# A change to a kernel

A Trainium2 kernel in raw Bass. Each change is traced through the code before it is run; then its result is given, and at the end why.

## The inputs

From the reference program:

~~~python
kernel_name = 'mk_decoder_preln_d2_seqx_r4_87e854'
~~~

The reference program's inputs, by name, type and shape:

~~~text
x: float32 [16, 256, 256]
ctx_1024: float32 [16, 256, 256]
fside_BxSxS2_0: float32 [16, 256, 256]
mask_BxS2_if1: int32 [16, 256]
L0_attn_q: float32 [256]
L0_attn_k: float32 [256]
L0_attn_log_decay: float32 [16]
L0_attn_norm_weight: float32 [256]
L0_attn_o_w: float32 [256, 256]
L0_xattn_Wq: float32 [256, 256]
L0_xattn_bq: float32 [256]
L0_xattn_Wk: float32 [256, 256]
L0_xattn_bk: float32 [256]
L0_xattn_Wv: float32 [256, 256]
L0_xattn_bv: float32 [256]
L0_xattn_Wo: float32 [256, 256]
L0_xattn_bo: float32 [256]
L0_ffn_gate_w: float32 [8, 256]
L0_ffn_w1: float32 [8, 256, 1024]
L0_ffn_b1: float32 [8, 1024]
L0_ffn_w2: float32 [8, 1024, 256]
L0_ffn_b2: float32 [8, 256]
L1_attn_ln1_g: float32 [256]
L1_attn_ln1_b: float32 [256]
L1_attn_ln2_g: float32 [256]
L1_attn_ln2_b: float32 [256]
L1_attn_time_decay: float32 [256]
L1_attn_time_first: float32 [256]
L1_attn_time_mix_k: float32 [256]
L1_attn_time_mix_v: float32 [256]
L1_attn_time_mix_r: float32 [256]
L1_attn_att_Wk: float32 [256, 256]
L1_attn_att_Wv: float32 [256, 256]
L1_attn_att_Wr: float32 [256, 256]
L1_attn_att_Wo: float32 [256, 256]
L1_attn_cm_k: float32 [256]
L1_attn_cm_r: float32 [256]
L1_attn_ffn_Wk: float32 [1024, 256]
L1_attn_ffn_Wr: float32 [256, 256]
L1_attn_ffn_Wv: float32 [256, 1024]
L1_xattn_Wq: float32 [256, 256]
L1_xattn_bq: float32 [256]
L1_xattn_Wk: float32 [256, 256]
L1_xattn_bk: float32 [256]
L1_xattn_Wv: float32 [256, 256]
L1_xattn_bv: float32 [256]
L1_xattn_Wo: float32 [256, 256]
L1_xattn_bo: float32 [256]
L1_xattn_lambda_bias: float32 []
L1_ffn_weight: float32 [256, 256]
L1_ffn_bias: float32 [256]
~~~

## The kernel

This version passes the check below. Parts that the changes do not touch are left out, as marked.

~~~python
from contextlib import ExitStack
import concourse.bass as bass
from concourse import mybir
F32 = mybir.dt.float32
BF16 = mybir.dt.bfloat16
F16 = mybir.dt.float16
FP8 = mybir.dt.float8e4
I32 = mybir.dt.int32
U32 = mybir.dt.uint32
ALU = mybir.AluOpType
ACT = mybir.ActivationFunctionType
AX = mybir.AxisListType
# ... lines 13 to 20 left out
DC = D // P
# ... lines 22 to 25 left out
HEAD = 1
class Chain:
    def __init__(self, eng, sem):
        self.eng, self.sem, self.n = eng, sem, 0
    def done(self, ins):
        self.n += 1
        return ins.then_inc(self.sem, 1)
    def wait(self):
        self.eng.wait_ge(self.sem, self.n)
    def close(self):
        self.wait()
        self.eng.sem_clear(self.sem)
        self.n = 0
def wait_alone(eng, stood, *waits):
    for sem, n in waits:
        eng.wait_ge(sem, n + HEAD)
    eng.sem_inc(stood, 1)
# ... lines 43 to 59 left out
def layer_norm_stats(dve, chain, src, stats, aggr, measured):
    for t in range(TB):
        chain.done(dve.bn_stats(stats[:, t, :], src(t)))
    chain.wait()
    for t in range(TB):
        last = dve.bn_aggr(aggr[:, t, :], stats[:, t, :])
    last.then_inc(measured, 1)
def inverse_root(pool, out, in_, scale, add, minus_half, summed, ready, turn, stood):
    pool.tensor_scalar(out, in_, scale, add, ALU.mult, ALU.add).then_inc(summed, 1)
    wait_alone(pool, stood, (summed, turn + 1))
    pool.tensor_tensor(out, out, minus_half, ALU.pow).then_inc(ready, 1)
def layer_norm_apply(dve, src, out, aggr, rstd, normed):
    for t in range(TB):
        last = dve.tensor_scalar(out(t), src(t), aggr[:, t, 0:1], rstd[:, t:t + 1], ALU.subtract, ALU.mult)
# ... lines 74 to 79 left out
    after = 1 if ahead == 1 else 3
# ... lines 81 to 88 left out
def has_next(b, ahead=1):
    return not isinstance(b, int) or b + ahead < B
# ... lines 91 to 125 left out
def decay_attention(nc, ins, X, x):
    with Phase(nc, "dec") as ph:
# ... lines 128 to 163 left out
        stood_p = ph.own("stood_p")
# ... lines 165 to 181 left out
        def _(pool):
# ... lines 183 to 193 left out
            def norm_root(n):
                wait_alone(pool, stood_p, (measured, n + 1))
                inverse_root(pool, rstd[:, :], aggr[:, :, 1], 1.0, LN_EPS, minus_half[:, :], var_eps, rstd_ready, n, stood_p)
# ... lines 197 to 199 left out
            for b, h, s in turns(pool, ahead=3):
                wait_alone(pool, stood_p, (sum_sq_ready, b + 1))
                inverse_root(pool, rms[:, :], sum_sq[:, :], 1.0 / D, 1e-6, minus_half[:, :], mean_eps, rms_ready, b, stood_p)
# ... lines 203 to 278 left out
        def _(dve):
            dve.wait_ge(loaded, 16 * n_loads)
            dve.tensor_tensor(qk[:, :], q_col[:, :], k_col[:, :], ALU.mult).then_inc(qk_ready, 1)
# ... lines 282 to 284 left out
            chain.wait()
# ... lines 286 to 294 left out
            def scan(n, s):
                dve.wait_ge(v_ready, n + 1 + HEAD)
                for c in range(DC):
                    last = dve.tensor_tensor_scan(o[:, s, c, :], lam[:, c:c + 1].broadcast_to([P, S]),
                                                  v[:, s, c, :], 0.0, ALU.mult, ALU.add)
# ... lines 300 to 309 left out
            for b, h, s in turns(dve, ahead=3):
# ... lines 311 to 319 left out
                for t in range(TB):
                    last = dve.scalar_tensor_tensor(tile_of(X, b, t), p_y[s][:, t * D:(t + 1) * D], rms[:, t:t + 1],
                                                    tile_of(X, b, t), ALU.mult, ALU.add)
# ... lines 323 to 325 left out
PAIRS = H // 2
UNITS = TB * PAIRS
# ... lines 328 to 331 left out
def cross_attention(nc, ins, X, layer, causal):
    low = causal
    DT = BF16 if low else F32
    name = f"L{layer}_xattn_"
    with Phase(nc, f"xa{layer}") as ph:
        ident = ph.sb("ident", [P, P], F32)
        ident_d = ph.sb("ident_d", [P, P], DT) if low else ident
# ... lines 339 to 341 left out
        cols_d = ph.sb("cols_d", [P, 2, DC])
        rows = ph.sb("rows", [P, 2, D])
        rows_d = ph.sb("rows_d", [P, 2, D], DT) if low else rows
        side = ph.sb("side", [P, 2, 4])
        parity = ph.sb("parity", [P, 2])
# ... lines 347 to 353 left out
        ctx_d = ph.sb("ctx_d", [P, TB, D], DT) if low else None
# ... lines 355 to 360 left out
        q_r = ph.sb("q_r", [P, DC, S], DT) if low else None
        q_f = ph.sb("q_f", [P, DC, S], DT) if low else None
        k_r = ph.sb("k_r", [P, DC, S], DT) if low else None
        v_r = ph.sb("v_r", [P, TB, D], DT) if low else None
        v_f = ph.sb("v_f", [P, TB, D], DT) if low else None
# ... lines 366 to 376 left out
        y_r = ph.sb("y_r", [P, TB, D], DT) if low else None
        y_f = ph.sb("y_f", [P, TB, D], DT if low else F32)
        p_a = [ph.ps(f"p_a{i}") for i in range(2)]
        p_ad = [a[:, :].bitcast(BF16)[:, 0:512] if low else a for a in p_a]
# ... lines 381 to 383 left out
        names = ("loaded_w loaded_c ident_ready turned freed consts cast ones_set "
                 "measured var_eps rstd_ready normed turned_x x_ready c_ready k_proj k_read q_proj q_read v_proj v_read "
                 "q_ready k_ready v_ready off_ready neg_ready scored shifted exped p_turned p_copied_a p_copied_v pv sums_read sums_turned "
                 "o_ready turned_o oT_ready y_ready y_read y_biased added chain_v chain_a chain_p stood_v stood_p").split()
        (loaded_w, loaded_c, ident_ready, turned, freed, consts, cast, ones_set,
         measured, var_eps, rstd_ready, normed, turned_x, x_ready, c_ready, k_proj, k_read, q_proj, q_read, v_proj, v_read,
         q_ready, k_ready, v_ready, off_ready, neg_ready, scored, shifted, exped, p_turned, p_copied_a, p_copied_v, pv, sums_read, sums_turned,
         o_ready, turned_o, oT_ready, y_ready, y_read, y_biased, added, chain_v, chain_a, chain_p, stood_v, stood_p) = (
            ph.own(n) if n.startswith(OWN) else ph.sem(n) for n in names)
        if not low:
            k_read, q_read, v_read, y_read = k_ready, q_ready, v_ready, y_biased
# ... lines 395 to 397 left out
        TURN, SUM = 2, 4
        AT_NORM, AT_X, AT_O, AT_K, AT_Y, AT_Q, AT_V = 1, 4, 7, 8, 9, 11, 13
        def keys(t):
            return (t + 1) * P if causal else S
        def live(b, m):
            return m >= 0 or not at(b, 0)
        def at(b, n):
            return isinstance(b, int) and b == n
        def has_before(b):
            return not at(b, 0)
        def tile_done(b, n):
            if n % PAIRS or not live(b, n - 1) or (at(b, B) and n > 0):
                return None
            return TB * b + n // PAIRS
        def has_next(b):
            return not isinstance(b, int) or b < B - 1
        @block.sync
        def _(sp):
            def load(b, h, s):
                sp.dma_start(ctx[:, s, :, :], ins["ctx_1024"][bass.ds(b, 1), :, :].rearrange("a (t p) d -> p (a t) d", p=P)).then_inc(ctx_in[s], 16)
                if causal:
                    sp.dma_start(raw[:, s, :], ins["mask_BxS2_if1"][bass.ds(b, 1), :].rearrange("a k -> (a k)").partition_broadcast(P)).then_inc(raw_in[s], 16)
                else:
                    sp.dma_start(raw[:, s, :, :], ins["fside_BxSxS2_0"][bass.ds(b, 1), :, :].rearrange("a (t p) k -> p (a t) k", p=P)).then_inc(raw_in[s], 16)
            load(0, 0, 0)
            for n, m in enumerate(("Wq", "Wk", "Wv", "Wo")):
                sp.dma_start(w_nat[:, n, :, :], ins[name + m].rearrange("(c p) d -> p c d", p=P)).then_inc(loaded_w, 16)
            with nc.allow_non_contiguous_dma(reason="vectors of 256 numbers"):
                for n, m in enumerate(("bq", "bk")):
                    sp.dma_start(cols[:, n, :], columns(ins[name + m])).then_inc(loaded_c, 16)
                for n, m in enumerate(("bv", "bo")):
                    sp.dma_start(rows[:, n, :], ins[name + m].partition_broadcast(P)).then_inc(loaded_c, 16)
                if not causal:
                    sp.dma_start(lam_b[:, :], ins["L1_xattn_lambda_bias"].partition_broadcast(P)).then_inc(loaded_c, 16)
            for b, h, s in turns(sp):
                if has_next(b):
                    if has_before(b):
                        sp.wait_ge(cast if low else turned_x, b + HEAD)
                        sp.wait_ge(neg_ready, b + HEAD)
                    load(b + 1, h + s, 1 - s)
        n_cols = 4 if causal else 5
        @block.gpsimd
        def _(pool):
            make_identity(pool, ident[:, :], ident_ready)
            chain = Chain(pool, chain_p)
            pool.wait_ge(ident_ready, 2 + HEAD)
            if low:
                chain.done(pool.tensor_copy(ident_d[:, :], ident[:, :]))
            chain.done(pool.memset(minus_half[:, :], -0.5))
            chain.done(pool.memset(v[:, :, :, :, :], 1.0))
            chain.done(pool.memset(side[:, :, :], -1.0 / DH ** 0.5))
            chain.wait()
            for n in range(2):
                chain.done(pool.affine_select(out=side[:, n, :], in_=side[:, n, :], compare_op=ALU.is_ge, fill=0.0,
                                              base=-DH * n, pattern=[[-2 * DH, 4]], channel_multiplier=1))
            chain.wait()
            for n in range(2):
                chain.done(pool.affine_select(out=side[:, n, :], in_=side[:, n, :], compare_op=ALU.is_ge, fill=0.0,
                                              base=DH * n + DH - 1, pattern=[[2 * DH, 4]], channel_multiplier=-1))
            chain.wait()
            pool.sem_inc(ones_set, 1)
            def prepare(b, h, s):
                if low:
                    pool.wait_ge(ctx_in[s], 16 * h + 16)
                    wait_alone(pool, stood_p, (turned_x, b))
                    pool.tensor_copy(ctx_d[:, :, :], ctx[:, s, :, :]).then_inc(cast, 1)
                wait_alone(pool, stood_p, (measured, b + 1))
                inverse_root(pool, rstd[:, :], aggr[:, :, 1], 1.0, LN_EPS, minus_half[:, :], var_eps, rstd_ready, b, stood_p)
                pool.wait_ge(raw_in[s], 16 * h + 16)
                if not isinstance(b, int) or b >= 2:
                    pool.wait_ge(shifted, UNITS * (b - 1) + HEAD)
                pool.sem_inc(stood_p, 1)
                if causal:
                    pool.tensor_scalar(key_off[:, s, :], raw[:, s, :], 0.0, OFF, ALU.is_le, ALU.mult).then_inc(off_ready, 1)
                    wait_alone(pool, stood_p, (off_ready, b + 1))
                    for t in range(TB):
                        last = pool.affine_select(out=neg[:, s, t, :], in_=key_off[:, s, :], compare_op=ALU.is_ge,
                                                  fill=OFF, base=t * P, pattern=[[-1, S]], channel_multiplier=1)
                    last.then_inc(neg_ready, 1)
                else:
# ... lines 478 to 495 stand in the diff
                    wait_alone(pool, stood_p, (pv, UNITS * (b - 1)))
                for t in range(TB):
                    chain.done(pool.tensor_tensor(v_f[:, t, :], v_r[:, t, :], rows_d[:, 0, :], ALU.add))
                chain.wait()
                pool.tensor_copy(v[:, s, :, :, 0:DH], v_f[:, :, :].rearrange("p t (h r) -> p t h r", r=DH)).then_inc(v_ready, 1)
            def add(b):
                wait_alone(pool, stood_p, (y_biased, b + 1))
                pool.tensor_tensor(X[:, bass.ds(TB * b, TB), :], y_f[:, :, :], X[:, bass.ds(TB * b, TB), :], ALU.add).then_inc(added, 1)
# ... lines 504 to 510 stand in the diff
                if has_next(b):
                    prepare(b + 1, h + s, 1 - s)
# ... lines 513 to 519 stand in the diff
            return (p_copied_a, (m + 1) // 2) if m % 2 else (p_copied_v, m // 2 + 1)
        @block.tensor
        def _(pe):
            def turn(bank, tiles, done):
                for c in range(DC):
                    for t in range(TB):
                        last = pe.transpose(bank[:, c * S + t * P:c * S + (t + 1) * P], tiles(t)[:, c * P:(c + 1) * P], ident_d[:, :])
                if done is not None:
                    last.then_inc(done, 1)
            def project(bank, n, src, done):
                for oc in range(DC):
                    for ic in range(DC):
                        last = pe.matmul(bank[:, oc * S:(oc + 1) * S], w[:, n, ic, oc * P:(oc + 1) * P],
                                         src[:, ic, :], start=(ic == 0), stop=(ic == DC - 1))
                last.then_inc(done, 1)
            def project_rows(bank, src, n, done):
                for t in range(TB):
                    for ic in range(DC):
                        last = pe.matmul(bank[:, t * D:(t + 1) * D], src[:, ic, t * P:(t + 1) * P], w[:, n, ic, :],
                                         start=(ic == 0), stop=(ic == DC - 1))
                last.then_inc(done, 1)
            def turn_inputs(b, h, s):
                pe.wait_ge(normed, b + 1 + HEAD)
                if low:
                    pe.wait_ge(cast, b + 1 + HEAD)
                else:
                    pe.wait_ge(ctx_in[s], 16 * h + 16)
                if not at(b, 0):
                    pe.wait_ge(v_read, b + HEAD)
                    pe.wait_ge(q_read, b + HEAD)
                turn(p_ad[0], lambda t: xn[:, t, :], None)
                turn(p_ad[1], lambda t: ctx_d[:, t, :] if low else ctx[:, s, t, :], turned_x)
            def project_keys(b):
                pe.wait_ge(c_ready, b + 1 + HEAD)
                project(p_a[1], 1, cT, k_proj)
            def project_queries(b):
                pe.wait_ge(x_ready, b + 1 + HEAD)
                pe.wait_ge(k_read, b + 1 + HEAD)
                project(p_a[1], 0, xT, q_proj)
            def project_values(b):
                if not at(b, 0) and not at(b, 1):
                    pe.wait_ge(y_read, b - 1 + HEAD)
                project_rows(p_a[0], cT, 2, v_proj)
            def scores(b, s, n):
                t, j = divmod(n, PAIRS)
                if n == 0:
                    pe.wait_ge(q_ready, b + 1 + HEAD)
                    pe.wait_ge(k_ready, b + 1 + HEAD)
                if live(b, n - 2):
                    pe.wait_ge(shifted, UNITS * b + n - 1 + HEAD)
                for e in range(2):
                    h = 2 * j + e
                    c, r = h // 8, 32 * (h % 8 // 2)
                    last = pe.matmul(p_s[n % 2][:, e * S:e * S + keys(t)], q[r:r + 32, s, e, c, t * P:(t + 1) * P],
                                     k[r:r + 32, s, c, 0:keys(t)], start=True, stop=True)
                last.then_inc(scored, 1)
            def turn_unit(b, m):
                t = m % UNITS // PAIRS
                pe.wait_ge(exped, UNITS * b + m + 1 + HEAD)
                if live(b, m - 2):
                    former, count = copied(m - 2)
                    pe.wait_ge(former, UNITS // 2 * b + count + HEAD)
                for e in range(2):
                    for kt in range(keys(t) // P):
                        last = pe.transpose(p_p[m % 2][:, (e * TB + kt) * P:(e * TB + kt + 1) * P],
                                            pr[:, m % RB, e, kt * P:(kt + 1) * P], ident[:, :])
                last.then_inc(p_turned, 1)
            def sum_unit(b, s, m):
                t, j = divmod(m % UNITS, PAIRS)
                nk = keys(t) // P
                own, count = copied(m)
                pe.wait_ge(own, UNITS // 2 * b + count + HEAD)
                if j == 0:
                    if t == 0:
                        pe.wait_ge(v_ready, b + 1 + HEAD)
                    if not at(b, 0):
                        pe.wait_ge(o_ready, TB * (b - 1) + t + 1 + HEAD)
                for e in range(2):
                    h = 2 * j + e
                    for kt in range(nk):
# ... lines 600 to 609 left out
            if not low:
# ... lines 611 to 613 left out
            pe.wait_ge(freed, (1 if low else 4) + HEAD)
# ... lines 615 to 619 left out
            for b, h, s in turns(pe, drain=True):
                for n in range(UNITS):
                    if at(b, B) and n > AT_Y:
                        break
                    if not at(b, B):
                        scores(b, s, n)
                    if live(b, n - TURN) and (not at(b, B) or n < TURN):
                        turn_unit(b, n - TURN)
                    if live(b, n - SUM) and (not at(b, B) or n < SUM):
                        sum_unit(b, s if n >= SUM else 1 - s, n - SUM)
                    done = tile_done(b, n - SUM - 1)
                    if done is not None:
                        turn_sums((n - SUM - 2) % UNITS // PAIRS, done)
# ... lines 633 to 644 left out
                    if n == AT_Q and has_next(b):
# ... lines 646 to 648 left out
        def turned_unit(m):
            nk = keys(m % UNITS // PAIRS) // P
            return prT[:, m % RB, :, 0:nk, :], p_p[m % 2][:, :].rearrange("p (e k q) -> p e k q", e=2, k=TB)[:, :, 0:nk, :]
        @block.scalar
        def _(act):
            def read_x(b):
                act.wait_ge(turned_x, b + 1 + HEAD)
                if not at(b, 0):
                    act.wait_ge(q_proj, b + HEAD)
                act.activation(flat(xT[:, :, :]), p_ad[0][:, :], ACT.Copy).then_inc(x_ready, 1)
            def read_keys(b):
                act.wait_ge(k_proj, b + 1 + HEAD)
                if not at(b, 0):
                    act.wait_ge(k_ready, b + HEAD)
                act.activation(flat(k_r[:, :, :]), p_a[1][:, :], ACT.Copy).then_inc(k_read, 1)
            def read_queries(b, s):
                act.wait_ge(q_proj, b + 1 + HEAD)
                if low:
                    if not at(b, 0):
                        act.wait_ge(q_ready, b + HEAD)
                    act.activation(flat(q_r[:, :, :]), p_a[1][:, :], ACT.Copy).then_inc(q_read, 1)
                else:
                    if not at(b, 0):
                        act.wait_ge(scored, UNITS * (b - 1) + HEAD)
                    for e in range(2):
                        for c in range(DC):
                            last = act.activation(q[:, s, e, c, :], p_a[1][:, c * S:(c + 1) * S], ACT.Identity,
                                                  bias=q_bias[:, c, e:e + 1], scale=parity[:, e:e + 1])
                    last.then_inc(q_ready, 1)
            def read_values(b):
                act.wait_ge(v_proj, b + 1 + HEAD)
                if not at(b, 0):
                    act.wait_ge(v_ready, b + HEAD)
                act.activation(flat(v_r[:, :, :]), p_a[0][:, :], ACT.Copy).then_inc(v_read, 1)
            act.wait_ge(loaded_w, 64)
            if low:
                act.activation(w[:, :, :, :], w_nat[:, :, :, :], ACT.Copy).then_inc(freed, 1)
            else:
                evacuate_blocks(act, [flat(w[:, n, :, :]) for n in range(4)], p_a, turned, freed)
            act.wait_ge(consts, 1 + HEAD)
            read_x(0)
            if low:
                read_keys(0)
            read_queries(0, 0)
            if low:
                read_values(0)
            for b, h, s in turns(act, drain=True):
                for n in range(UNITS):
                    if at(b, B) and n > AT_Y:
                        break
                    if not at(b, B):
                        t = n // PAIRS
                        act.wait_ge(shifted, UNITS * b + n + 1 + HEAD)
                        if live(b, n - RB):
                            act.wait_ge(p_turned, UNITS * b + n - RB + 1 + HEAD)
                        for e in range(2):
                            last = act.activation(pr[:, n % RB, e, 0:keys(t)], sc[:, n % RB, e, 0:keys(t)], ACT.Exp,
                                                  bias=nmax[:, n % RB, e:e + 1], scale=-1.0)
                        last.then_inc(exped, 1)
                    m = n - TURN
                    if m % 2 == 1 and live(b, m) and (not at(b, B) or n < TURN):
                        act.wait_ge(p_turned, UNITS * b + m + 1 + HEAD)
                        if live(b, m - RB):
                            act.wait_ge(pv, UNITS * b + m - RB + 1 + HEAD)
                        act.activation(*turned_unit(m), ACT.Copy).then_inc(p_copied_a, 1)
                    done = tile_done(b, n - SUM)
                    if done is not None:
                        act.wait_ge(pv, UNITS * b + n - SUM + HEAD)
                        if not (at(b, 0)):
                            act.wait_ge(sums_turned, done - 1 + HEAD)
                        act.activation(flat(sums[:, :, :]), p_o[(n - SUM - 1) % UNITS // PAIRS][:, :], ACT.Copy).then_inc(sums_read, 1)
                    if n == AT_X and has_next(b):
                        read_x(b + 1)
                    if n == AT_O and has_before(b):
                        act.wait_ge(turned_o, b + HEAD)
                        if not at(b, 1):
                            act.wait_ge(y_ready, b - 1 + HEAD)
                        act.activation(flat(oT[:, :, :]), p_ad[0][:, :], ACT.Copy).then_inc(oT_ready, 1)
                    if n == AT_K and has_next(b) and low:
                        read_keys(b + 1)
                    if n == AT_Y and has_before(b) and low:
                        act.wait_ge(y_ready, b + HEAD)
                        if not at(b, 1):
                            act.wait_ge(y_biased, b - 1 + HEAD)
                        act.activation(flat(y_r[:, :, :]), p_a[0][:, :], ACT.Copy).then_inc(y_read, 1)
                    if n == AT_Q and has_next(b):
                        read_queries(b + 1, 1 - s)
                    if n == AT_V and has_next(b) and low:
                        read_values(b + 1)
        @block.vector
        def _(dve):
            chain = Chain(dve, chain_v)
            def measure(b):
                layer_norm_stats(dve, chain, lambda t: tile_of(X, b, t), stats, aggr, measured)
            def norm(b):
                dve.wait_ge(rstd_ready, b + 1 + HEAD)
                if not at(b, 0):
                    dve.wait_ge(turned_x, b + HEAD)
                layer_norm_apply(dve, lambda t: tile_of(X, b, t), lambda t: xn[:, t, :], aggr, rstd, normed)
            def read_context(b):
                dve.wait_ge(turned_x, b + 1 + HEAD)
                if not at(b, 0):
                    dve.wait_ge(v_proj, b + HEAD)
                dve.tensor_copy(flat(cT[:, :, :]), p_ad[1][:, :]).then_inc(c_ready, 1)
            def finish_keys(b, s):
                dve.wait_ge(k_read if low else k_proj, b + 1 + HEAD)
                if not at(b, 0):
                    dve.wait_ge(scored, UNITS * (b - 1) + HEAD)
                for c in range(DC):
                    last = dve.tensor_scalar(k[:, s, c, :], k_r[:, c, :] if low else p_a[1][:, c * S:(c + 1) * S],
                                             cols_d[:, 1, c:c + 1], None, ALU.add)
# ... lines 760 to 765 stand in the diff
                    dve.wait_ge(pv, UNITS * (b - 1) + HEAD)
                for t in range(TB):
                    last = dve.tensor_tensor(v[:, s, t, :, 0:DH], p_a[0][:, t * D:(t + 1) * D].rearrange("p (h r) -> p h r", r=DH),
                                             rows[:, 0, :].rearrange("p (h r) -> p h r", r=DH), ALU.add)
                last.then_inc(v_ready, 1)
            dve.wait_ge(loaded_c, 16 * n_cols)
            dve.wait_ge(ones_set, 1 + HEAD)
            chain.done(dve.tensor_reduce(parity[:, :], side[:, :, :], AX.X, ALU.add))
            if low:
                chain.done(dve.tensor_copy(rows_d[:, :, :], rows[:, :, :]))
                chain.done(dve.tensor_copy(q_r[:, 0, 0:2 * DC], flat(cols[:, :, :])))
                chain.wait()
                chain.done(dve.tensor_copy(flat(cols_d[:, :, :]), q_r[:, 0, 0:2 * DC]))
            else:
                chain.wait()
                for e in range(2):
                    chain.done(dve.tensor_scalar(q_bias[:, :, e], cols[:, 0, :], parity[:, e:e + 1], None, ALU.mult))
                chain.done(dve.tensor_copy(cols_d[:, :, :], cols[:, :, :]))
                chain.done(dve.tensor_scalar(lam_b[:, :], lam_b[:, :], -1.0, None, ALU.mult))
            chain.wait()
            dve.sem_inc(consts, 1)
            measure(0)
# ... lines 788 to 794 stand in the diff
                for n in range(UNITS):
                    if at(b, B) and n > AT_Y + 1:
                        break
                    if not at(b, B):
                        t = n // PAIRS
                        if n == 0:
                            dve.wait_ge(neg_ready, b + 1 + HEAD)
                            dve.sem_inc(stood_v, 1)
                        if live(b, n - RB):
                            wait_alone(dve, stood_v, (scored, UNITS * b + n + 1), (exped, UNITS * b + n - RB + 1))
                        else:
                            dve.wait_ge(scored, UNITS * b + n + 1 + HEAD)
                        for e in range(2):
                            last = dve.tensor_tensor_reduce(
                                out=sc[:, n % RB, e, 0:keys(t)], in0=p_s[n % 2][:, e * S:e * S + keys(t)],
                                in1=neg[:, s, t, 0:keys(t)], scale=1.0, scalar=3e38, op0=ALU.add, op1=ALU.min,
                                accum_out=nmax[:, n % RB, e:e + 1])
                        last.then_inc(shifted, 1)
                    m = n - TURN
                    if m % 2 == 0 and live(b, m) and (not at(b, B) or n < TURN):
                        dve.wait_ge(p_turned, UNITS * b + m + 1 + HEAD)
                        if live(b, m - RB):
                            dve.wait_ge(pv, UNITS * b + m - RB + 1 + HEAD)
                        dve.tensor_copy(*turned_unit(m)).then_inc(p_copied_v, 1)
                    m = n - SUM - 2
                    done = tile_done(b, m)
                    if done is not None:
                        t = (m - 1) % UNITS // PAIRS
                        dve.wait_ge(sums_turned, done + HEAD)
                        heads = p_o[t][:, 0:H * VW].rearrange("p (h r) -> p h r", r=VW)
                        chain.done(dve.reciprocal(inv[:, t, :], heads[:, :, DH]))
                        chain.wait()
                        if m > 0 and not at(b, 0) and not at(b, 1):
                            dve.wait_ge(turned_o, b - 1 + HEAD)
                        dve.tensor_tensor(o[:, t, :].rearrange("p (h r) -> p h r", r=DH), heads[:, :, 0:DH],
                                          inv[:, t, :].unsqueeze(2).broadcast_to([P, H, DH]), ALU.mult).then_inc(o_ready, 1)
                    if n == AT_NORM and has_next(b):
                        measure(b + 1)
                    if n == AT_NORM + 1 and has_next(b):
                        norm(b + 1)
                    if n == AT_X and has_next(b):
                        read_context(b + 1)
                    if n == AT_K + 1 and has_next(b):
                        finish_keys(b + 1, 1 - s)
                    if n == AT_Y + 1 and has_before(b):
                        dve.wait_ge(y_read if low else y_ready, b + HEAD)
                        y_src = flat(y_r[:, :, :]) if low else p_a[0][:, :]
                        if not at(b, 1):
                            dve.wait_ge(added, b - 1 + HEAD)
                        for t in range(TB):
                            last = dve.tensor_tensor(y_f[:, t, :], y_src[:, t * D:(t + 1) * D], rows_d[:, 1, :], ALU.add)
                        last.then_inc(y_biased, 1)
                    if n == AT_V + 1 and has_next(b) and not low:
                        finish_values(b + 1, 1 - s)
                chain.close()
            dve.wait_ge(added, B + HEAD)
G = 256
TG = G // P
NG = 2 * B * S // G + E - 1
RING = 3
GR = 8
def experts_ffn(nc, ins, X):
    rows_in = nc.dram_tensor("moe_rows_in", (NG * G, D), F32, kind="Internal").ap()
    rows_out = nc.dram_tensor("moe_rows_out", (NG * G, D), F32, kind="Internal").ap()
    with Phase(nc, "moe") as ph:
        ident = ph.sb("ident", [P, P])
        below = ph.sb("below", [P, P])
        ones = ph.sb("ones", [P, P])
        zeros = ph.sb("zeros", [P, D])
        minus_half = ph.sb("minus_half", [P, TB])
        gate = ph.sb("gate", [E, D])
        gateT = ph.sb("gateT", [P, DC, E])
        b1_nat = ph.sb("b1_nat", [E * HC, P])
        b1 = ph.sb("b1", [P, E * HC])
        b2 = ph.sb("b2", [P, E, D])
        stats = ph.sb("stats", [P, TB, 6])
        aggr = ph.sb("aggr", [P, TB, 2])
        rstd = ph.sb("rstd", [P, TB])
        XN = ph.sb("XN", [P, NT, D])
        XN_s = [ph.sb(f"XN_s{i}", [P, TB, D]) for i in range(2)]
        xT = ph.sb("xT", [P, 2, DC, S])
        lg = ph.sb("lg", [P, NT, E])
        falling = ph.sb("falling", [P, E])
        ramp_i = ph.sb("ramp_i", [P, NG], I32)
        ramp = ph.sb("ramp", [P, NG])
        steps = ph.sb("steps", [P, B])
        best = ph.sb("best", [P, 2, NT])
        pick = ph.sb("pick", [P, 2, NT, E])
        cand = ph.sb("cand", [P, NT, E])
        cmax = ph.sb("cmax", [P, NT])
        lg2 = ph.sb("lg2", [P, NT, E])
        probs = ph.sb("probs", [P, NT, E])
        zsum = ph.sb("zsum", [P, NT])
        gap = ph.sb("gap", [P, NT])
        wsum = ph.sb("wsum", [P, NT])
        wt = ph.sb("wt", [P, 2, NT])
        both = ph.sb("both", [P, NT, E])
        before = ph.sb("before", [P, NT, E])
        total = ph.sb("total", [P, NT, E])
        upto = ph.sb("upto", [P, NT, E])
        over = ph.sb("over", [P, E, B])
        ngroups = ph.sb("ngroups", [P, E])
        gend = ph.sb("gend", [P, E])
        gstart = ph.sb("gstart", [P, E])
        passed = ph.sb("passed", [P, NG, E - 1])
        owner = ph.sb("owner", [P, NG])
        owner_i = ph.sb("owner_i", [P, NG], I32)
        place = ph.sb("place", [P, 2, NT])
        place_i = ph.sb("place_i", [P, 2, NT], U32)
        w1 = ph.sb("w1", [P, RING, DC, HID])
        w2 = ph.sb("w2", [P, RING, HC, D])
        gx = ph.sb("gx", [P, RING, TG, D])
        gT = ph.sb("gT", [P, RING, DC, G])
        hT = ph.sb("hT", [P, HC, G])
        gy = ph.sb("gy", [P, RING, TG, D])
        got = ph.sb("got", [P, GR, D])
        p_t = ph.ps("p_t")
        p_c = ph.ps("p_c")
        p_h = [ph.ps(f"p_h{i}") for i in range(3)]
        p_y = ph.ps("p_y")
        names = ("loaded zeroed ident_ready set_up turned freed measured var_eps rstd_ready normed noted turned_x xT_ready logits lg_read "
                 "gap_ready exp_ready both_ready counted routed scattered gT_turned gT_ready hidden gelu_ready y_ready gy_ready stored "
                 "combined chain_v chain_p stood_p").split()
        s_ = {n: ph.own(n) if n.startswith(OWN) else ph.sem(n) for n in names}
        fed = [ph.own(f"fed{i}") for i in range(RING)]
        kept = [ph.sem(f"kept{i}") for i in range(RING)]
        gathered = [ph.own(f"gathered{i}") for i in range(GR)]
        block = ph.block()
        def groups(eng):
            for r in range(RING):
                yield 0, r, r
            with eng.Fori(0, NG // RING - 2) as i:
                for r in range(RING):
                    yield i + 1, RING * (i + 1) + r, r
            for r in range(RING):
# ... lines 930 to 961 left out
        def _(pool):
# ... lines 963 to 968 left out
            chain.wait()
# ... lines 970 to 972 left out
            chain.wait()
            chain.done(pool.tensor_scalar(falling[:, :], ramp[:, 0:E], -1.0, float(E), ALU.mult, ALU.add))
            chain.done(pool.tensor_scalar(steps[:, :], ramp[:, 0:B], float(G), None, ALU.mult))
            chain.wait()
            pool.sem_inc(s_["set_up"], 1)
            for b in range(2):
                wait_alone(pool, s_["stood_p"], (s_["measured"], b + 1))
                inverse_root(pool, rstd[:, :], aggr[:, :, 1], 1.0, LN_EPS, minus_half[:, :], s_["var_eps"], s_["rstd_ready"], b, s_["stood_p"])
            for b, h, s in turns(pool, ahead=2):
                if has_next(b, 2):
                    wait_alone(pool, s_["stood_p"], (s_["measured"], b + 3))
                    inverse_root(pool, rstd[:, :], aggr[:, :, 1], 1.0, LN_EPS, minus_half[:, :], s_["var_eps"], s_["rstd_ready"], b + 2, s_["stood_p"])
# ... lines 985 to 1103 left out
        def _(dve):
            chain = Chain(dve, s_["chain_v"])
            def step(ins_):
                chain.done(ins_)
                chain.wait()
# ... lines 1109 to 1135 left out
            for k, src in ((0, lg), (1, lg2)):
                step(dve.tensor_reduce(best[:, k, :], src[:, :, :], AX.X, ALU.max))
                step(dve.tensor_tensor(cand[:, :, :], src[:, :, :], by_tile(best[:, k, :]), ALU.is_equal))
                step(dve.tensor_tensor(cand[:, :, :], cand[:, :, :], by_expert(falling[:, :]), ALU.mult))
                step(dve.tensor_reduce(cmax[:, :], cand[:, :, :], AX.X, ALU.max))
                step(dve.tensor_tensor(pick[:, k, :, :], cand[:, :, :], by_tile(cmax[:, :]), ALU.is_equal))
                if k == 0:
                    step(dve.scalar_tensor_tensor(flat(lg2[:, :, :]), flat(pick[:, 0, :, :]), -OFF, flat(lg[:, :, :]), ALU.mult, ALU.add))
# ... lines 1144 to 1146 left out
            chain.wait()
# ... lines 1148 to 1151 left out
            step(dve.tensor_tensor(wt[:, 1, :], gap[:, :], wt[:, 0, :], ALU.mult))
# ... lines 1153 to 1155 left out
            for k in range(2):
                chain.done(dve.tensor_tensor(wt[:, k, :], wt[:, k, :], wsum[:, :], ALU.mult))
            dve.wait_ge(s_["counted"], 1 + HEAD)
            step(dve.tensor_copy(total[:, :, :].rearrange("p t e -> p (t e)"), p_t[:, 0:NT * E]))
            for e in range(E):
                chain.done(dve.tensor_tensor_scan(upto[:, :, e], ones[:, 0:NT], total[:, :, e], 0.0, ALU.mult, ALU.add))
            chain.wait()
# ... lines 1163 to 1165 left out
            step(dve.tensor_tensor_scan(gend[:, :], ones[:, 0:E], ngroups[:, :], 0.0, ALU.mult, ALU.add))
            step(dve.tensor_tensor(gstart[:, :], gend[:, :], ngroups[:, :], ALU.subtract))
            step(dve.tensor_scalar(gstart[:, :], gstart[:, :], float(G), None, ALU.mult))
# ... lines 1169 to 1171 left out
            for k in range(2):
                step(dve.tensor_tensor(cand[:, :, :], pick[:, k, :, :], before[:, :, :], ALU.mult))
# ... lines 1174 to 1194 left out
            for n in range(2 * NT):
# ... lines 1196 to 1199 left out
                dve.scalar_tensor_tensor(X[:, t, :], got[:, n % GR, :], wt[:, k, t:t + 1], X[:, t, :], ALU.mult, ALU.add).then_inc(s_["combined"], 1)
            dve.wait_ge(s_["combined"], 2 * NT + HEAD)
R_CAP = 85.0
def time_channel_mix(nc, ins, X):
    L = "L1_attn_"
    with Phase(nc, "mix") as ph:
# ... lines 1206 to 1216 left out
        at = {n: i for i, n in enumerate(vec_names)}
        def col(n, c):
            return vec[:, at[n], c:c + 1]
# ... lines 1220 to 1256 left out
        names = ("loaded ident_ready set_up turned freed consts turned_x xa_ready mixed_ready projected vals_ready run_ready "
                 "d_fall d_gain top_ready d_old d_new fall_ready gain_ready old_ready new_ready r_capped er_ready scans_ready "
                 "part_a part_b part_c out_ready att_ready turned_m xc_ready mixed2_ready hidden relu_ready squared r2_ready "
                 "r2_capped kv_ready er2_ready g_ready g_sum added chain_v chain_p stood_v stood_p").split()
# ... lines 1261 to 1279 left out
        def _(pool):
# ... lines 1281 to 1288 left out
            chain.wait()
            pool.sem_inc(s_["set_up"], 1)
            chain.close()
            def root(k, b):
                wait_alone(pool, s_["stood_p"], (measured[k], b + 1))
                inverse_root(pool, rstd[:, k, :], aggr[:, k, :, 1], 1.0, LN_EPS, minus_half[:, :], var_eps[k], rstd_ready[k], b, s_["stood_p"])
# ... lines 1295 to 1299 left out
            def combine(n):
                pool.wait_ge(s_["new_ready"], n + 1 + HEAD)
                pool.wait_ge(s_["vals_ready"], n + 1 + HEAD)
                pool.tensor_tensor(a[:, :, :], e_new[:, :, :], vals[:, :, :], ALU.mult).then_inc(s_["part_a"], 1)
                pool.wait_ge(s_["scans_ready"], n + 1 + HEAD)
                pool.wait_ge(s_["old_ready"], n + 1 + HEAD)
                pool.tensor_tensor(a2[:, :, :], e_old[:, :, :], num[:, :, 0:S], ALU.mult).then_inc(s_["part_b"], 1)
# ... lines 1307 to 1396 left out
        def _(act):
# ... lines 1398 to 1403 left out
            act.activation(decay[:, :], vec[:, at["time_decay"], :], ACT.Exp).then_inc(s_["freed"], 1)
# ... lines 1405 to 1455 left out
        def _(dve):
            chain = Chain(dve, s_["chain_v"])
            dve.wait_ge(s_["freed"], n_blocks + 1 + HEAD)
            chain.done(dve.tensor_scalar(decay[:, :], decay[:, :], -1.0, None, ALU.mult))
            chain.wait()
# ... lines 1461 to 1467 left out
            def mix(out, name, src, change, done):
                for c in range(DC):
                    last = dve.scalar_tensor_tensor(out[:, c, :], change[:, c, :], col(name, c), src[:, c, 0:S], ALU.mult, ALU.add)
# ... lines 1471 to 1482 left out
            def mix_time(n):
                dve.wait_ge(s_["xa_ready"], n + 1 + HEAD)
                chain.done(dve.tensor_tensor(dif[:, :, :], xa[:, :, 1:S + 1], xa[:, :, 0:S], ALU.subtract))
                chain.wait()
# ... lines 1487 to 1504 left out
            def run_sums(n):
                dve.wait_ge(s_["gain_ready"], n + 1 + HEAD)
                dve.wait_ge(s_["vals_ready"], n + 1 + HEAD)
                chain.done(dve.tensor_tensor(gain_v[:, :, :], gain[:, :, :], vals[:, :, :], ALU.mult))
                dve.wait_ge(s_["fall_ready"], n + 1 + HEAD)
                for c in range(DC):
                    chain.done(dve.tensor_tensor_scan(den[:, c, 1:S + 1], fall[:, c, :], gain[:, c, :], 0.0, ALU.mult, ALU.add))
                chain.wait()
                for c in range(DC):
                    last = dve.tensor_tensor_scan(num[:, c, 1:S + 1], fall[:, c, :], gain_v[:, c, :], 0.0, ALU.mult, ALU.add)
                last.then_inc(s_["scans_ready"], 1)
            def finish_time(n):
                dve.wait_ge(s_["old_ready"], n + 1 + HEAD)
                dve.wait_ge(s_["new_ready"], n + 1 + HEAD)
                chain.done(dve.tensor_tensor(a3[:, :, :], e_old[:, :, :], den[:, :, 0:S], ALU.mult))
                chain.wait()
                chain.done(dve.tensor_tensor(a3[:, :, :], a3[:, :, :], e_new[:, :, :], ALU.add))
                dve.wait_ge(s_["er_ready"], n + 1 + HEAD)
                chain.wait()
                chain.done(dve.scalar_tensor_tensor(flat(a3[:, :, :]), flat(e_r[:, :, :]), 1.0, flat(a3[:, :, :]), ALU.add, ALU.mult))
                chain.wait()
                chain.done(dve.reciprocal(a3[:, :, :], a3[:, :, :]))
                chain.wait()
                dve.wait_ge(s_["part_c"], n + 1 + HEAD)
                dve.tensor_tensor(mixed_out[:, :, :], a[:, :, :], a3[:, :, :], ALU.mult).then_inc(s_["out_ready"], 1)
# ... lines 1530 to 1547 left out
            for b, h, s in turns(dve, ahead=2):
# ... lines 1549 to 1551 left out
                chain.wait()
# ... lines 1553 to 1560 left out
                chain.wait()
# ... lines 1562 to 1576 left out
                chain.wait()
# ... lines 1578 to 1582 left out
                chain.wait()
                dve.wait_ge(s_["kv_ready"], b + 1 + HEAD)
                dve.tensor_tensor(flat(g[:, :, :]), p_kv[:, :], flat(g[:, :, :]), ALU.mult).then_inc(s_["g_ready"], 1)
                chain.close()
            dve.wait_ge(s_["added"], B + HEAD)
def float8_ffn(nc, ins, X, out):
    FAR = 128.0
    with Phase(nc, "ffn") as ph:
# ... lines 1591 to 1613 left out
        names = ("loaded ident_ready ident_b_ready w_ready w_turned wt_ready measured var_eps rstd_ready normed quantised turned_x xT_ready "
                 "y_ready y_read biased added stored chain_v stood_p").split()
# ... lines 1616 to 1627 left out
        def _(pool):
# ... lines 1629 to 1633 left out
            def norm_root(n):
                wait_alone(pool, s_["stood_p"], (s_["measured"], n + 1))
                inverse_root(pool, rstd[:, :], aggr[:, :, 1], 1.0, LN_EPS, minus_half[:, :], s_["var_eps"], s_["rstd_ready"], n, s_["stood_p"])
# ... lines 1637 to 1699 left out
        def _(dve):
            chain = Chain(dve, s_["chain_v"])
            def step(ins_):
                chain.done(ins_)
                chain.wait()
# ... lines 1705 to 1709 left out
            step(dve.tensor_scalar(far[:, :, :], w_nat[:, :, :], 0.25, None, ALU.mult))
            step(dve.tensor_copy(far8[:, :, :], far[:, :, :], saturate=False))
            step(dve.tensor_copy(far[:, :, :], far8[:, :, :]))
            step(dve.tensor_tensor(is_far[:, :, :], w_nat[:, :, :], w_nat[:, :, :], ALU.mult))
            step(dve.tensor_scalar(is_far[:, :, :], is_far[:, :, :], FAR * FAR, None, ALU.is_gt))
            step(dve.scalar_tensor_tensor(flat(far[:, :, :]), flat(far[:, :, :]), 4.0, flat(near[:, :, :]), ALU.mult, ALU.subtract))
            step(dve.tensor_tensor(far[:, :, :], far[:, :, :], is_far[:, :, :], ALU.mult))
# ... lines 1717 to 1721 left out
            def norm(n):
                dve.wait_ge(s_["rstd_ready"], n + 1 + HEAD)
                for t in range(TB):
                    chain.done(dve.tensor_scalar(xn[:, t, :], tile_of(X, n, t), aggr[:, t, 0:1], rstd[:, t:t + 1], ALU.subtract, ALU.mult))
                chain.wait()
# ... lines 1727 to 1786 left out
~~~

## The check

Each version is built for the chip and then run in the instruction-level simulator with its race detector on. The run must end, and the outputs must be finite and agree with the reference within bounds. A version can fail by a data race, a semaphore race, a deadlock, NaN or inf, wrong values, a read of memory that it has not written, or a refusal by the build. The simulator fills memory that was never written with NaN and refuses most reads of bytes that still belong to an earlier tile. The race detector takes semaphore waits and drains, with what follows from them, as order. Queue order serves between TensorE's matmuls and transposes, except in the row-tile case below; on another engine it does not order a compute instruction's write after an earlier compute instruction's read, whatever the distance. It also counts as data races, when nothing orders them, two engines on one PSUM bank and 32-partition quadrant, reads included; two matmuls from different row tiles of one tiling mode into one bank and quadrant; and two Pool instructions in which different Q7 cores both read or both write the same 16 partitions, the cores being counted from each operand's start partition. A wait on an engine's compute instruction covers its earlier compute instructions. Most reads of SBUF or PSUM bytes last written under another tensor's name are refused, padding included.

## Change 1, to the kernel above

~~~diff
--- before.py
+++ after.py
@@ -478,18 +478,6 @@
                     pool.tensor_scalar(neg[:, s, :, :], raw[:, s, :, :], lam_b[:, 0:1], None, ALU.mult).then_inc(neg_ready, 1)
             if not causal:
                 pool.wait_ge(consts, 1 + HEAD)
-            def finish_queries(b, s):
-                wait_alone(pool, stood_p, (q_read, b + 1))
-                if not at(b, 0):
-                    wait_alone(pool, stood_p, (scored, UNITS * (b - 1)))
-                for c in range(DC):
-                    chain.done(pool.tensor_scalar(q_f[:, c, :], q_r[:, c, :], cols_d[:, 0, c:c + 1], None, ALU.add))
-                chain.wait()
-                for e in range(2):
-                    last = pool.tensor_scalar(q[:, s, e, :, :], q_f[:, :, :], parity[:, e:e + 1], None, ALU.mult)
-                    if e == 0:
-                        chain.done(last)
-                last.then_inc(q_ready, 1)
             def finish_values(b, s):
                 wait_alone(pool, stood_p, (v_read, b + 1))
                 if not at(b, 0):
@@ -504,7 +492,6 @@
             prepare(0, 0, 0)
             if low:
                 pool.wait_ge(consts, 1 + HEAD)
-                finish_queries(0, 0)
                 finish_values(0, 0)
             chain.close()
             for b, h, s in turns(pool, drain=True):
@@ -513,7 +500,6 @@
                 if has_before(b):
                     add(b - 1)
                 if has_next(b) and low:
-                    finish_queries(b + 1, 1 - s)
                     finish_values(b + 1, 1 - s)
                 chain.close()
         def copied(m):
@@ -760,6 +746,16 @@
                     if c < DC - 1:
                         chain.done(last)
                 last.then_inc(k_ready, 1)
+            def finish_queries(b, s):
+                dve.wait_ge(q_read, b + 1 + HEAD)
+                if not at(b, 0):
+                    dve.wait_ge(scored, UNITS * (b - 1) + HEAD)
+                for c in range(DC):
+                    chain.done(dve.tensor_scalar(q_f[:, c, :], q_r[:, c, :], cols_d[:, 0, c:c + 1], None, ALU.add))
+                chain.wait()
+                for e in range(2):
+                    last = dve.tensor_scalar(q[:, s, e, :, :], q_f[:, :, :], parity[:, e:e + 1], None, ALU.mult)
+                last.then_inc(q_ready, 1)
             def finish_values(b, s):
                 dve.wait_ge(v_proj, b + 1 + HEAD)
                 if not at(b, 0):
@@ -788,7 +784,9 @@
             norm(0)
             read_context(0)
             finish_keys(0, 0)
-            if not low:
+            if low:
+                finish_queries(0, 0)
+            else:
                 finish_values(0, 0)
             chain.close()
             for b, h, s in turns(dve, drain=True):
~~~

### Trace

1. The hunks, in order.
 - Hunk 1 (pool): deletes the Pool `finish_queries`, which read `q_r`, `cols_d` and `parity`, wrote `q_f` and `q`, waited on `q_read` and `scored`, and incremented `q_ready`, `chain_p` and `stood_p`.
 - Hunk 2 (pool): deletes the call `finish_queries(0, 0)` before the loop.
 - Hunk 3 (pool): deletes the call `finish_queries(b + 1, 1 - s)` inside `turns(pool, drain=True)`.
 - Hunk 4 (vector): adds a `finish_queries` on `dve` with the same buffers, `chain_v`, and an increment of `q_ready`.
 - Hunk 5 (vector): before the loop, `low` now calls `finish_queries(0, 0)`, otherwise `finish_values(0, 0)`.

2. Waits that go with hunk 1. The Pool block waited on `q_read` at b + 1, on `scored` at UNITS * (b - 1), and on its chain. Does other Pool work rest on them? `finish_values` has its own `wait_alone(pool, stood_p, (v_read, b + 1))` and, past turn 0, `(pv, UNITS * (b - 1))`. Its chain is waited before the copy into `v`. Its rewrite of `v_f` must follow the previous copy's read of it: `read_values(b)` on ScalarE waits for `v_ready` at b + HEAD before raising `v_read` again, and `v_ready` sits on that copy. That order holds without the deleted block. `stood_p` is raised once fewer per deleted wait; no printed line waits on it.

3. Hunk 2 with hunk 5, turn 0. Can the new `finish_queries(0, 0)` get its input? The `dve` stream runs `measure(0)`, `norm(0)`, `read_context(0)`, `finish_keys(0, 0)`, then the new call. It waits for `dve.wait_ge(q_read, b + 1 + HEAD)`, value 2. ScalarE raises `q_read` in `read_queries(0, 0)` after `q_proj` reaches 2. `project_queries(0)` needs `x_ready` and `k_read`, both of which ScalarE raises in `read_x(0)` and `read_keys(0)`. None of these needs a later `dve` instruction, so there is no cycle in the prologue. PE's prologue order is in omitted lines; no printed line puts an obstacle there.

4. Operands of hunk 4. `q_r` and `q_f` are BF16 `[P, DC, S]`, and `cols_d` and `parity` are fp32 `[P, 1]` columns. A VectorE pointer scalar may be read at its own dtype, as the Trainium skill's VectorE page states, so both `tensor_scalar` forms are legal on SBUF. Everything starts at partition 0.

5. Writers before readers for hunk 4. `parity` comes from `tensor_reduce` through `chain.done`, and `cols_d` from the `tensor_copy` out of `q_r`; both precede a `chain.wait()` that is followed by `dve.sem_inc(consts, 1)`. `q_r` held the `cols` detour first, and ScalarE overwrites it only after `act.wait_ge(consts, 1 + HEAD)`. The two adds into `q_f` go through `chain.done` and `chain.wait()` before the e loop reads them. Of the two writes to `q`, the second carries `q_ready`; a wait on it covers the first. Turn 0 is sound.

6. `chain_v` count. Does the new call upset `chain.close()`? It adds DC to `n`, and `close` waits for that `n`, clears, and sets 0. The unchained e = 0 and e = 1 instructions raise no chain semaphore. The count agrees.

7. Hunk 3: who takes over the per-turn call? The deleted line ran for each b with a successor, so `q_ready` rose once per b. The diff's vector hunks contain only the definition and `finish_queries(0, 0)`. The printed `dve` loop body, from `for n in range(UNITS):` to `chain.close()`, calls `measure`, `norm`, `read_context`, `finish_keys(b + 1, 1 - s)` at AT_K + 1, the `y_f` block at AT_Y + 1, and `finish_values` under `not low` at AT_V + 1. No `finish_queries` appears there, and no part of that body is omitted.

8. Is there another producer of `q_ready` when `low`? ScalarE's `read_queries` raises `q_ready` only in its `else` arm; under `low` it raises `q_read` by `act.activation(flat(q_r[:, :, :]), p_a[1][:, :], ACT.Copy).then_inc(q_read, 1)`. So in the causal layer `q_ready` gets exactly one increment and stands at 2 counting HEAD.

9. Running turn 0: PE `scores(0, s, 0)` waits for `q_ready` at 0 + 1 + HEAD = 2, which passes. At n = AT_Q = 11, ScalarE's `read_queries(1, 1)` waits for `q_ready` at 1 + HEAD = 2, which passes too, and raises `q_read` to 3. `finish_keys(1, 1)` raises `k_ready` to 3. Nothing writes `q[:, 1, ...]`.

10. Turn 1: PE reaches `scores(1, s, 0)` and `pe.wait_ge(q_ready, b + 1 + HEAD)`, value 3, while the semaphore stays at 2. Could some later engine act raise it? `dve` in turn 1 stops at n = 0 or soon after on `scored` at UNITS + 1 + HEAD, which only PE raises. ScalarE stops on `shifted`, which `dve` raises. Pool eventually stops in `add` or in a wait on their products. PE is in order, so it never moves on. A middle or last turn is never reached. B exceeds 1, since the code has cases for b >= 2.

11. Does a read of unwritten `q` slot 1 come earlier? The matmul reading it stands behind the blocked wait, so that read is never issued. A race before turn 1 is also not visible: the rewrite of `q_f` by a second `finish_queries`, which would need order after the e loop's reads, never takes place.

12. Other paths. The non-causal layer keeps ScalarE's `q_ready` and its `finish_values(0, 0)` under `else`, so it is unaffected.

13. Weighing. The loss of the per-turn producer of `q_ready` is certain on every schedule; no printed line shows an earlier fault in turn 0. The forecast is that the causal layer hangs at its second sequence, with PE waiting for `q_ready` = 3 and the other engines waiting behind it.

Verdict before the run: it deadlocks (chance of passing: 2 in 100).

### Result

The version deadlocked.

~~~text
DeadlockException: Deadlock detected!
simulate(): machine quiescent with 5 timeline(s) still parked — deadlock:
  The program has branches, so an instruction said to be still to come may never run.
  Core 0: PE is stuck at I-1215 (EventSemaphore, just before kernel.py:559): xa0_q_ready (Sem121) is 2 and must be >= 3. Everything found on this core that adds to it has run; SP I-689 (EventSemaphore) is the last in program order.
  Core 0: ACT is stuck at I-2217 (RegisterAlu, just before kernel.py:691): xa0_shifted (Sem127) is 17 and must be >= 18. DVE I-11686 (ISA, kernel.py:806) would add 1, but comes 5 instructions after I-2815, where DVE is stuck; 47 more instructions would add to it.
  Core 0: SP is stuck at I-11410 (FusedRegOps, just before kernel.py:417): xa0_neg_ready (Sem125) is 3 and must be >= 4. PL I-896 (TensorScalarAffineSelect, kernel.py:474) would add 1, but comes 11 instructions after I-876, where PL is stuck; 1 more instruction would add to it.
  Core 0: PL is stuck at I-876 (EventSemaphore, just before kernel.py:68): xa0_measured (Sem108) is 3 and must be >= 4. DVE I-2856 (BNStatsAggregate, kernel.py:65) would add 1, but comes 20 instructions after I-2815, where DVE is stuck; 1 more instruction would add to it.
  Core 0: DVE is stuck at I-2815 (RegisterAlu, just before kernel.py:806): xa0_scored (Sem126) is 17 and must be >= 18. PE I-1222 (Matmult, kernel.py:559) would add 1, but comes 3 instructions after I-1215, where PE is stuck; 47 more instructions would add to it.
~~~

## Trying a fix

Steps 7 to 10 found it: `xa0_q_ready` stays at 2 while PE needs 3. ACT, DVE, PL and SP wait behind PE. Hunk 3 dropped the per-turn call; VectorE must make it, after ScalarE's `read_queries` at `AT_Q`.

~~~diff
--- before.py
+++ after.py
@@ -843,4 +843,6 @@
                             last = dve.tensor_tensor(y_f[:, t, :], y_src[:, t * D:(t + 1) * D], rows_d[:, 1, :], ALU.add)
                         last.then_inc(y_biased, 1)
+                    if n == AT_Q + 1 and has_next(b) and low:
+                        finish_queries(b + 1, 1 - s)
                     if n == AT_V + 1 and has_next(b) and not low:
                         finish_values(b + 1, 1 - s)
~~~

Each turn with a successor now raises `q_ready` once. Rewriting `q_f` and `q_r` is ordered through `q_ready`, ScalarE's wait in `read_queries`, and `q_read`; the `scored` wait protects the `q` slot. By n = 12 VectorE has consumed that unit's scores, so PE has passed n = 11. The chain adds DC per turn before `chain.close()`. The main risk is the left-out PE lines, which likely issue `project_queries` by then. Chance of passing: 90 in 100.

The patched version passed the check.

The run confirms that one `finish_queries` per turn with a successor ends the deadlock, and that the left-out PE lines, at which the forecast guessed, do not block VectorE there; the patched version was not run on a chip. The patch cures the fault and keeps the whole move to VectorE. VectorE now waits for `q_read` inside its loop. Calling at `AT_V + 1` is another possible place, not run.

## Why change 1 failed

The deciding rule comes from the code: a wait whose count grows by one each turn needs one increment for each turn, so a producer that moves to another engine must take its loop call along with its prologue call.

Before the change, Pool's call `finish_queries(b + 1, 1 - s)` supplied that increment and the next turn's `q`.

A chip would hang too (not run): the Trainium skill's page on debugging hangs lists unsatisfiable semaphore waits as a cause.

The trace in hindsight. The forecast was right. Steps 7 to 10 decided it.

Step 10 is false where it says "A middle or last turn is never reached". That holds for PE, but SP waits on `neg_ready` at 4, and `b + HEAD` = 4 means that SP is in turn 3.

The result settles where Pool stops, which step 10 left open: at `measured`, in `prepare` for b = 2, before `add`. It also confirms that turn 0 gets through PE's prologue, which step 3 noted was left out. The possible `q_f` rewrite in step 11 does take place in the patched version, and it is ordered: `q_read` rises again only after ScalarE has waited for `q_ready`, which covers the earlier reads.

To carry over. When a function that signals a semaphore moves to another engine, list every call deleted, prologue and loop alike, and find its replacement; then count the increments against the consumer's wait in the second turn.
